# A change to a kernel

A Trainium2 kernel in raw Bass. Each change is traced through the code before it is run; then its result is given, and at the end why.

## The inputs

From the reference program:

~~~python
kernel_name = 'mk_conv_attn_hybrid_d4_conv_nchw384_r4_3f19fc'
~~~

The reference program's inputs, by name, type and shape:

~~~text
x: float32 [16, 96, 16, 16]
L0_conv_qkv_w: float32 [288, 96]
L0_conv_proj_w: float32 [96, 96]
L0_conv_proj_b: float32 [96]
L1_conv_Wq: float32 [96, 96]
L1_conv_Wk: float32 [96, 96]
L1_conv_Wv: float32 [96, 96]
L1_conv_head_w: float32 [6, 6]
L1_conv_gamma: float32 [6]
L1_conv_beta: float32 [6]
L1_conv_projW: float32 [96, 96]
L1_conv_projb: float32 [96]
L2_attn_w_attn: float32 [96, 288]
L2_attn_w_proj: float32 [96, 96]
L2_ffn_W1: float32 [384, 96]
L2_ffn_b1: float32 [384]
L2_ffn_W2: float32 [96, 384]
L2_ffn_b2: float32 [96]
L3_attn_qkv_w: float32 [288, 96]
L3_attn_qkv_b: float32 [288]
L3_attn_out_w: float32 [96, 96]
L3_attn_out_b: float32 [96]
L3_ffn_gate_w: float32 [96, 4]
L3_ffn_gate_b: float32 [4]
L3_ffn_w1: float32 [4, 96, 384]
L3_ffn_b1: float32 [4, 384]
L3_ffn_w2: float32 [4, 384, 96]
L3_ffn_b2: float32 [4, 96]
~~~

## The kernel

This version passes the check below. Parts that the changes do not touch are left out, as marked.

~~~python
import numpy as np
from contextlib import ExitStack
import concourse.bass as bass
from concourse import mybir
F32 = mybir.dt.float32
BF16 = mybir.dt.bfloat16
F32R = mybir.dt.float32r
ALU = mybir.AluOpType
ACT = mybir.ActivationFunctionType
AX = mybir.AxisListType
B, C, HH, WW = 16, 96, 16, 16
N = HH * WW
P = 128
NT = B * N // P
TPI = N // P
# ... lines 16 to 18 left out
NH, HD = 6, 16
# ... lines 20 to 29 left out
START = 1
# ... lines 31 to 43 left out
def columns(parts):
    at, where = 0, {}
# ... lines 46 to 65 left out
def hybrid_kernel(nc, x_d, w96_d, w128_d, out_d):
    ctx = ExitStack()
    with ctx:
        def sb(name, shape, dt=F32):
            return ctx.enter_context(nc.sbuf_tensor(name, shape, dt))
        sems = {}
        def sg(name):
            if name not in sems:
                sems[name] = ctx.enter_context(nc.semaphore(name))
            return sems[name]
        def own(l, what):
            return sg(f"l1_{what}" if l == 1 else f"causal_{what}")
        def upto(l, what, count):
            return own(l, what), count + (LOOP_ADDS[what] if l == 3 else 0)
        mix_d = nc.dram_tensor("l1_mix", [B, NH, N, HD], F32, kind="Internal").ap()
# ... lines 81 to 84 left out
        xn = sb("xn", [P, (B + 2) * N])
        tok_all = sb("tok", [P, TPI + NT, C])
        tok = tok_all[:, TPI:, :]
# ... lines 88 to 93 stand in the diff
        identb = sb("identb", [P, P], BF16)
        maskb = sb("maskb", [P, P], BF16)
# ... lines 96 to 100 left out
        kh = sb("kh", [P, 2, N])
        hl = sb("hl", [C, 2, 2, 2, N], F32R)
# ... lines 103 to 109 stand in the diff
        ots = sb("ots", [P, 2, N])
        onn = sb("onn", [P, 2, 4, C])
        w1hl = sb("w1hl", [P, 2, NE * HID], F32R)
        est = sb("est", [P, 2, TPI, NH, 6])
        esq = sb("esq", [P, TPI * NH, 2])
        ssq = sb("ssq", [P, 2, NH])
        var = sb("var", [P, 2, NH])
        eps = sb("eps", [P, 1])
        vsum = sb("vsum", [P, 2, C])
        sca = sb("sca", [P, 2, 2, NH])
# ... lines 120 to 122 left out
        ps = ctx.enter_context(nc.psum_tensor("ps", [P, 8, 512], F32))
        def wa(name, rows=P):
            a, b = C96[name]
            return w96[0:rows, a:b]
# ... lines 127 to 129 left out
        ident = wb("ident")
        def last_dim(ap, n):
            return ap.unsqueeze(ap.ndim).broadcast_to(list(ap.shape) + [n])
# ... lines 133 to 149 left out
        xsr = big[0:C, 2048:2048 + B * P].rearrange("p (i r) -> p i r", r=P)
        et = big[:, 4096:4096 + NH * 2 * N].rearrange("p (h x) -> p h x", h=NH)
# ... lines 152 to 175 left out
            return 6 if b == 0 else 7 if g == 0 else 5
        def ln3_place(g, b):
# ... lines 178 to 183 stand in the diff
        def blocks(l):
            return [(q, t) for t in range(TPI) for q in range(TPI) if l == 1 or t <= q]
        @block.sync
        def _(sp):
# ... lines 188 to 193 left out
            def stack(l, n, par):
                sp.wait_ge(*upto(l, "hi", n + 1))
                for t, (hq, hk) in enumerate(((0, 0), (0, 1), (1, 0), (1, 1))):
# ... lines 197 to 199 left out
                    for hh in range(2):
                        r0 = hh * 4 * HD + t * HD
                        sp.dma_start(qk[r0:r0 + HD, par, :, :, :].bitcast(F32),
                                     parts[hh * (C // 2):(hh + 1) * (C // 2)].bitcast(F32)).then_inc(own(l, f"stacked{par}"), 16)
            for m in range(B):
                sp.wait_ge(sg("l1_out"), m + 1)
                for q in range(TPI):
                    sp.dma_start(mix_d[m, :, q * P:(q + 1) * P, :].rearrange("g q d -> q g d"),
                                 on1[:, q, m + 1, :].rearrange("p (g d) -> p g d", d=HD)).then_inc(sg("l1_stored"), 16)
# ... lines 209 to 235 left out
        def _(pool):
            nc.gpsimd.memset(ones[:, :], 1.0).then_inc(sg("ones_set"), 1)
            nc.gpsimd.memset(l0_bd, 0.0).then_inc(sg("bd_zeroed"), 1)
            nc.gpsimd.memset(xn[:, B * N:], 1.0).then_inc(sg("pad_set"), 1)
# ... lines 240 to 247 left out
            pool.sem_inc(sg("zeroed"), START)
            for n, t in enumerate((qh[C:P], xn[C:P, 0:B * N], xb[C:P], kh[C:P], oc[C:P], vh[:, :, :, :, :], qk[:, :, :, :, :].bitcast(F32),
                      tok_all[:, 0:TPI, :], on_all[:, 0:TPI, :])):
                pool.wait_ge(sg("zeroed"), START + n)
                nc.gpsimd.memset(t, 0.0).then_inc(sg("zeroed"), 1)
            pool.wait_ge(sg("zeroed"), START + 9)
# ... lines 254 to 258 left out
            nc.gpsimd.tensor_copy(identb[:, :], ident).then_inc(sg("bf_consts"), 1)
            nc.gpsimd.tensor_copy(maskb[:, :], wb("mask")).then_inc(sg("bf_consts"), 1)
            pool.wait_ge(sg("pad_set"), 1)
            def stage(l, n, par):
                pool.wait_ge(sg("pad_set"), 1)
                nc.gpsimd.tensor_copy(xb[0:C, par, :], xn[0:C, bass.ds(n * N, N)]).then_inc(own(l, "xb"), 1)
# ... lines 265 to 270 left out
            def link(ins):
                chain[0] += 1
                ins.then_inc(sg("pool_chain"), 1)
                pool.wait_ge(sg("pool_chain"), chain[0])
            pool.sem_inc(sg("causal_normed"), DONE2)
            def normed_image(l, m, par):
                pool.wait_ge(*upto(l, "rs", m + 1))
                pool.wait_ge(*upto(l, "t_ps", m - 1 + DONE2))
                nc.gpsimd.tensor_copy(onn[:, par, 0:TPI, :], tok_all[:, bass.ds((m + 1) * TPI, TPI), :]).then_inc(own(l, "picked"), 1)
                x = onn[:, par, 0:TPI, :]
                pool.wait_ge(*upto(l, "picked", 2 * m + 1))
                nc.gpsimd.tensor_tensor(x, x, cmv[:, par, :, 0:1].broadcast_to([P, TPI, C]), ALU.subtract).then_inc(own(l, "picked"), 1)
                pool.wait_ge(*upto(l, "picked", 2 * m + 2))
                last = nc.gpsimd.tensor_tensor(x, x, last_dim(lnr[:, par, 0:TPI], C), ALU.mult)
# ... lines 285 to 304 stand in the diff
                link(nc.gpsimd.tensor_scalar(add, rs, -1.0 / N, None, ALU.mult))
                link(nc.gpsimd.tensor_tensor(add, add, wb("l1_beta"), ALU.add))
                nc.gpsimd.tensor_tensor(o, o, mid_dim(last_dim(rs, HD), 1, TPI), ALU.mult)
                link(nc.gpsimd.tensor_tensor(vo, vo, last_dim(add, HD), ALU.mult))
# ... lines 309 to 317 left out
            for l in (1, 2, 3):
                pool.wait_ge(sg("w96_loaded"), 16)
# ... lines 320 to 326 stand in the diff
                        pool.wait_ge(sg("l1_s_ps"), i * 3 + 3)
                        if i + 2 < B:
# ... lines 329 to 336 left out
                    for g in range(8):
                        normed_tokens(g)
                        if g < 2:
                            pool.wait_ge(sg("l2_xn"), 1)
                            pool.wait_ge(sg("l1_v_ps"), B)
# ... lines 342 to 363 left out
                if l == 1:
                    nc.gpsimd.tensor_copy(w1hl[:, 0, :], wa("f3_w1")).then_inc(sg("f3_whi"), 1)
                    pool.wait_ge(sg("f3_whi"), 1)
                    nc.gpsimd.tensor_tensor(w1hl[:, 1, :], wa("f3_w1"), w1hl[:, 0, :].bitcast(F32), ALU.subtract).then_inc(sg("f3_wlo"), 1)
                if l == 3:
                    pool.wait_ge(*upto(l, "et0", START + 3 * B))
                    pool.wait_ge(*upto(l, "et1", START + 3 * B))
                    pool.wait_ge(*upto(l, "added", B + 1 + START))
                if l == 2:
                    for step in F2_DVE:
                        if step[0] in "ay":
                            k, g = "ay".index(step[0]), int(step[1])
                            pool.wait_ge(sg(f"f2_amax{k}"), g + 1)
                            nc.gpsimd.partition_all_reduce(amax[:, 2 * k + 1, g:g + 1], amax[:, 2 * k, g:g + 1], P,
                                                           bass.bass_isa.ReduceOp.max).then_inc(sg(f"f2_gmax{k}"), 1)
# ... lines 379 to 390 left out
        def _(act):
            for name in ["l1_et0", "l1_et1", "causal_et1"]:
                act.sem_inc(sg(name), START)
# ... lines 394 to 415 left out
            def ln3_channels(g):
                for b in range(2):
                    bank, t, n = ln3_place(g, b)
                    act.wait_ge(sg("ln3_t_ps"), 2 * g + b + 1)
                    nc.scalar.activation(xn[0:C, t * P:(t + n) * P], ps[0:C, bank, 0:n * P], ACT.Copy).then_inc(sg("l3_xn"), 1)
# ... lines 421 to 424 left out
            def tokens_to_sbuf(g):
                act.wait_ge(sg("l0_xt_ps"), g + 1)
                nc.scalar.activation(l0_xt[:, g * 4:(g + 1) * 4, 0:C], ps[:, 4 + g % 4, 0:4 * C].rearrange("p (t c) -> p t c", c=C),
                                     ACT.Copy).then_inc(sg("l0_xt"), 1)
            def affinities_to_sbuf(g):
                act.wait_ge(sg("l0_at_ps"), g + 1)
                nc.scalar.activation(l0_at[:, g * 512:(g + 1) * 512], ps[0:B * M, 4 + g % 4, :], ACT.Copy).then_inc(sg("l0_at"), 1)
# ... lines 432 to 445 left out
            nc.scalar.activation(stft[:, :], ps[0:B * M, 0, P:P + C], ACT.Copy).then_inc(sg("l0_act"), 1)
            def copy_probs(l, k, h, hh):
                w = len(blocks(l)) * P
                act.wait_ge(*upto(l, "tr", TR0 + 2 * k + hh + 1))
                nc.scalar.activation(et[:, h, 0:w], ps[:, 4 + hh, 0:w], ACT.Copy).then_inc(own(l, f"et{hh}"), 1)
            def exps(l, k, kp, ke):
# ... lines 452 to 456 left out
                for hh in range(2):
                    for qc in range(TPI):
                        w = scores_cols(l, qc)
                        src = ps[:, 2 * kp + hh, qc * N:qc * N + w]
                        last = nc.scalar.activation(ee[:, ke, hh, qc, 0:w], src, ACT.Exp, bias=nmax[:, kp, hh, qc:qc + 1])
                    last.then_inc(own(l, "exp"), 1)
            def queries(l, n, par, m=0):
                act.wait_ge(*upto(l, "q_ps", n + 1))
                if l == 1:
# ... lines 466 to 468 left out
                    nc.scalar.activation(qs[:, :], ps[0:C, 7, 0:N], ACT.Copy, scale=QS).then_inc(sg("l1_q_sb"), 1)
                    nc.scalar.activation(kh[0:C, par, :], ps[0:C, 7, N:2 * N], ACT.Copy).then_inc(sg("l1_k_sb"), 1)
                    if n < 2:
                        act.wait_ge(sg("l1_q_sb"), n + 1)
                        act.wait_ge(sg("l0_out_ps"), 8)
                        for g in range(NH // 2, NH):
                            last = nc.scalar.activation(qh[0:C, par, g, :], qs[:, :], ACT.Copy, scale=wa("l1_hw", C)[:, g:g + 1])
                        last.then_inc(sg("l1_qmix_act"), 1)
                else:
                    if not isinstance(n, int) or n >= 2 or l == 3:
                        act.wait_ge(*upto(l, f"stacked{par}", m * STK))
                    nc.scalar.activation(hl[:, par, :, 0, :], ps[0:C, 7, :].rearrange("p (a t) -> p a t", a=2), ACT.Copy).then_inc(own(l, "hi"), 1)
            def binary_weights(g):
                act.wait_ge(sg("f2_z"), 1)
                n = HID // NG
                nc.scalar.activation(wa("f2_w1", C)[:, g * n:(g + 1) * n], wa("f2_w1", C)[:, g * n:(g + 1) * n], ACT.Sign,
# ... lines 485 to 487 left out
                nc.scalar.activation(v, v, ACT.Sign, bias=amax[:, 3, g:g + 1]).then_inc(sg("f2_w2s"), 1)
# ... lines 489 to 494 stand in the diff
            def deviation(l, m, par):
# ... lines 496 to 498 left out
                nc.scalar.activation(r, cmv[:, par, :, 1], ACT.Ln, bias=eps[:, :]).then_inc(own(l, "logs"), 1)
                act.wait_ge(*upto(l, "logs", m + 1))
                nc.scalar.activation(r, r, ACT.Exp, scale=-0.5).then_inc(own(l, "rs"), 1)
            logs = [0]
            def mixed_copy(g):
# ... lines 504 to 506 left out
                nc.scalar.activation(mixt[0:C, g % 2, :], ps[0:C, 4 + g % 2, :], ACT.Copy).then_inc(sg("l1_mt"), 1)
            def mixed_tokens(g):
                act.wait_ge(sg("l1_y_ps"), g + 1)
                nc.scalar.activation(tok[:, g * 4:(g + 1) * 4, :], ps[:, 2 + g % 2, 0:4 * C].rearrange("p (t c) -> p t c", c=C),
                                     ACT.Copy).then_inc(sg("l1_tok"), 1)
# ... lines 512 to 521 left out
            def normed_channels(g):
                act.wait_ge(sg("l1_t_ps"), g + 1)
                nc.scalar.activation(xn[0:C, g * 512:(g + 1) * 512], ps[0:C, g % 2, :], ACT.Copy).then_inc(sg("l2_xn"), 1)
            def inverse_root(i):
                m = i - 2
                if 0 <= m < B:
                    act.wait_ge(sg("l1_var"), m + 1)
                    rs = sca[:, m % 2, 0, :]
                    nc.scalar.activation(rs, var[:, m % 2, :], ACT.Ln).then_inc(sg("l1_logs"), 1)
# ... lines 531 to 533 left out
            for l in (1, 2, 3):
                if l == 1:
# ... lines 536 to 538 left out
                    act.wait_ge(sg("zeroed"), START + 9)
# ... lines 540 to 564 left out
                def unit(j, k, i):
                    u, par = j % 3, j // 3
                    if l > 1 and u == 2:
# ... lines 568 to 574 stand in the diff
                            queries(l, i + 2, par)
                    if l > 1 and u == 0:
                        queries(l, i + 2, par, i // 2 + 1 if isinstance(i, int) else it + 1)
                        if not isinstance(i, int) or i >= 2:
# ... lines 579 to 591 left out
                        unit(i % 2 * 3 + u, 3 * i + u, i)
                if l > 1:
# ... lines 594 to 601 stand in the diff
                    deviation(l, B - 1, 1)
                if l == 1:
# ... lines 604 to 618 left out
                if l == 2:
                    for step in F2_ACT:
                        g = int(step[1])
                        if step[0] == "c":
                            for b in range(2):
                                for j in range(NJ):
                                    act.wait_ge(sg("f2_y1_ps"), g * 6 + (b * NJ + j + 1))
                                    nc.scalar.activation(y1[:, j, g * GT + b * (GT // 2):g * GT + (b + 1) * (GT // 2)], ps[:, b * NJ + j, 0:GT // 2],
                                                         ACT.Copy).then_inc(sg("f2_y1"), 1)
# ... lines 628 to 631 left out
            for g in range(8):
                act.wait_ge(sg("xres_ps"), g + 1)
                nc.scalar.activation(xc[:, g * 512:(g + 1) * 512], ps[0:C, g % 4, :], ACT.Copy).then_inc(sg("xres"), 1)
            def split_high(t):
                if t >= 2:
                    act.wait_ge(sg("moe_h_ps"), NS * (t - 1))
                nc.scalar.activation(xhl[:, t % 2, 0, :], xn[:, t * 512:(t + 1) * 512], ACT.Copy).then_inc(sg("moe_xhi"), 1)
            act.wait_ge(*upto(3, "xn", B))
# ... lines 640 to 656 left out
        def _(pe):
# ... lines 658 to 660 left out
            mm = nc.tensor.matmul
            def group_means(name):
                lo, hi = GROUP[name]
                pe.wait_ge(sg("gn_mv"), NORM[name])
                mm(ps[0:C, SUMS_AT[name], lo:hi], wb("avg3", C), chmv[0:C, lo:hi, 0], start=True, stop=True).then_inc(sg("gn_mg"), 1)
            def group_squares(name):
                lo, hi = GROUP[name]
                pe.wait_ge(sg("gn_e"), NORM[name])
                mm(ps[0:C, SUMS_AT[name], B + lo:B + hi], wb("avg3", C), st[0:C, 1, lo:hi], start=True, stop=True).then_inc(sg("gn_vg"), 1)
# ... lines 670 to 690 left out
                    last = nc.tensor.transpose(ps[:, 4 + g % 4, t * C:(t + 1) * C], xn[0:C, a:a + P], wb("ident", C)[:, 0:C])
# ... lines 692 to 699 left out
            def super_out(g):
# ... lines 701 to 703 left out
                mm(ps[0:C, 7 - g % 4, :], stft[:, :], l0_at[:, g * 512:(g + 1) * 512], start=True, stop=True).then_inc(sg("l0_out_ps"), 1)
# ... lines 705 to 727 left out
            nc.tensor.transpose(ps[0:C, 0, 0:B * M], stok[:, 0:C], wb("ident", B * M)[:, 0:B * M]).then_inc(sg("l0_ps"), 1)
# ... lines 729 to 736 left out
            mm(ps[0:C, 1, 0:B * M * M], wb("sum12", C), pr[:, :, :, :], start=True, stop=True).then_inc(sg("l0_ps"), 1)
# ... lines 738 to 742 left out
            mm(ps[0:B * M, 0, P:P + C], s64[0:ONE + 1, 4, :], wa("l0_p", ONE + 1), start=True, stop=True).then_inc(sg("l0_ps"), 1)
# ... lines 744 to 754 left out
            def score_unit(l, par, u, kp, k):
# ... lines 756 to 762 left out
                else:
# ... lines 764 to 769 left out
                    for hh in range(2):
                        diag = ps[:, 2 * kp + hh, :].rearrange("p (b t) -> p b t", t=P)[:, 0::3, :]
                        last = mm(diag, identb[:, :], mid_dim(maskb[:, :], 1, TPI), start=False, stop=True)
                last.then_inc(own(l, "s_ps"), 1)
            def project_qk(l, n, par):
                if l == 1 or l == 3 and isinstance(n, int) and n < 2:
# ... lines 776 to 779 left out
                    x = xn[:, n * N:(n + 1) * N]
                else:
                    pe.wait_ge(*upto(l, "xb", n + 1))
                    x = xb[:, par, :]
# ... lines 784 to 789 stand in the diff
                for what in ("q_sb", "k_sb") if l == 1 else ("hi", "lo"):
                    if l == 1:
# ... lines 792 to 794 left out
            def project_v(l, n, par):
                for t in range(TPI):
                    x = xn[:, n * N + t * P:n * N + (t + 1) * P] if l == 1 or l == 3 and isinstance(n, int) and n < 2 else xb[:, par, t * P:(t + 1) * P]
                    last = mm(ps[:, 7, t * C:(t + 1) * C], x, wa(f"l{l}_v"), start=True, stop=True)
                last.then_inc(own(l, "v_ps"), 1)
            def outputs(l, i):
                pe.wait_ge(*upto(l, "ot", i + 2))
                for q in range(TPI):
                    for g in range(2):
                        a = (q * 2 + g) * C
                        last = nc.tensor.transpose(ps[:, 6, a:a + C], ots[0:C, g, q * P:(q + 1) * P], wb("ident", C)[:, 0:C])
                last.then_inc(own(l, "oq"), 1)
            def outputs_back(l, i):
                pe.wait_ge(*upto(l, "on", i + 2))
                for q in range(TPI):
                    last = nc.tensor.transpose(ps[0:C, 6, q * P:(q + 1) * P], ob[:, q, :], ident)
                last.then_inc(own(l, "oc_ps"), 1)
            def image_back(l, m, par):
                pe.wait_ge(*upto(l, "normed", m + 1 + DONE2))
                for t in range(TPI):
                    last = nc.tensor.transpose(ps[0:C, 7, TPI * C + t * P:TPI * C + (t + 1) * P], onn[:, par, t, :], ident)
                last.then_inc(own(l, "t_ps"), 1)
            def project_outputs(l, i):
                pe.wait_ge(*upto(l, "oc", i + 2))
# ... lines 819 to 824 stand in the diff
                    for r in range(3):
                        last = mm(ps[32 * r:32 * (r + 1), 6, g * N + q0:(g + 1) * N], vh[:, par, tc, 3 * g + r, :],
                                  et[:, 3 * g + r, tc * N:tc * N + N - q0], start=(tc == 0), stop=(tc == TPI - 1))
                return last
            def keys_ready(l, n, m, par):
                if l == 1:
                    pe.wait_ge(sg("l1_qmix"), n + 1)
                    pe.wait_ge(sg("l1_qmix_act"), min(n + 1, 2))
# ... lines 833 to 845 stand in the diff
                if g >= 2:
                    pe.wait_ge(sg("l1_mt"), g - 1)
                for t in range(4):
                    last = nc.tensor.transpose(ps[0:C, 4 + g % 2, t * P:(t + 1) * P], tok[:, g * 4 + t, :], ident)
                last.then_inc(sg("l1_mt_ps"), 1)
            def project_mixed(g):
# ... lines 852 to 854 left out
                for t in range(4):
                    a = (g * 4 + t) * P
                    y = ps[:, 2 + g % 2, t * C:(t + 1) * C]
                    mm(y, mixt[0:ONE + 1, g % 2, t * P:(t + 1) * P], wa("l1_p", ONE + 1), start=True, stop=False)
                    last = mm(y, xc[:, a:a + P], wb("ident", C)[:, 0:C], start=False, stop=True)
# ... lines 860 to 875 left out
            for l in (1, 2, 3):
# ... lines 877 to 880 left out
                if l == 3:
# ... lines 882 to 897 left out
                    mm(ps[0:C, 6, :], ident[:, 0:C], xn[:, B * N:(B + 2) * N], start=True, stop=True)
                    pe.wait_ge(sg("l3_xn"), 2 * NG)
                if l == 1:
# ... lines 901 to 905 left out
                    fill(8)
# ... lines 907 to 913 stand in the diff
                    group_means("gn1b")
                    group_squares("gn1b")
                    pe.wait_ge(sg("norm_ve"), NORM["gn1b"])
                def unit(j, k, i):
                    u, par = j % 3, j // 3
                    npar = 1 - par
                    if l > 1 or k + 2 < 3 * B:
# ... lines 921 to 927 stand in the diff
                    if l > 1 and u == 0:
                        pe.wait_ge(sg("causal_added"), i + (LOOP_ADDS["added"] if l == 3 else 0) + START)
                        project_qk(l, i + 2, par)
                    for hh in range(2):
                        if l > 1 and u == 2 and hh == 1:
                            pe.wait_ge(*upto(l, "v_sb", i + 2))
                            if not isinstance(i, int) or i >= 2:
                                image_back(l, i - 2, par)
                            project_outputs(l, i - 1)
                        pe.wait_ge(*upto(l, "exp", 2 * k + (hh + 1)))
                        pe.wait_ge(*upto(l, f"et{hh}", START + k))
                        for b, (qc, tc) in enumerate(blocks(l)):
                            last = nc.tensor.transpose(ps[:, 4 + hh, b * P:(b + 1) * P], ee[:, u, hh, qc, tc * P:(tc + 1) * P], ident)
                        last.then_inc(own(l, "tr"), 1)
                    if u == 0:
                        if l == 1:
                            if i + 2 < B:
# ... lines 945 to 956 stand in the diff
                            pe.wait_ge(sg("f2_wsum"), 2)
                            mm(ps[0:C, 7, 400:400 + NG], ones[0:C, 0:C], s64[0:C, 0, 0:NG], start=True, stop=True)
# ... lines 959 to 971 stand in the diff
                    pe.wait_ge(sg("et_set"), 1)
# ... lines 973 to 975 left out
                if l > 1:
# ... lines 977 to 988 stand in the diff
                    for g in range(11):
# ... lines 990 to 1004 stand in the diff
                        if g == 6:
                            parts_ready(2, 0)
                            project_v(2, 0, 0)
# ... lines 1008 to 1014 stand in the diff
                    score_unit(2, 0, 0, 0, 0)
# ... lines 1016 to 1028 left out
                if l == 3:
                    pe.wait_ge(*upto(l, "added", B + 1 + START))
                    image_back(l, B - 1, 1)
                if l > 1:
# ... lines 1033 to 1036 left out
                    pe.wait_ge(*upto(l, "added", B + 1 + START))
# ... lines 1038 to 1071 left out
            pe.wait_ge(*upto(3, "xn", B))
# ... lines 1073 to 1100 left out
            nc.tensor.transpose(ps[:, 0, P:2 * P], gate[:, 0, :, :].rearrange("p t e -> p (t e)"), ident).then_inc(sg("moe_gate_ps"), 1)
# ... lines 1102 to 1108 left out
        def _(dve):
            dve.sem_inc(sg("causal_et0"), START)
            dve.sem_inc(sg("causal_added"), START)
# ... lines 1112 to 1114 left out
            def link(ins):
                chain[0] += 1
                ins.then_inc(sg("dve_chain"), 1)
                dve.wait_ge(sg("dve_chain"), chain[0])
# ... lines 1119 to 1177 left out
            V.tensor_tensor(a0[:, :, :], lg, last_dim(st[:, 4, :], M), ALU.subtract).then_inc(sg("l0_dve"), 1)
# ... lines 1179 to 1203 left out
            V.tensor_tensor(pr_f, sc, last_dim(s64[0:C, 3, :], M), ALU.subtract).then_inc(sg("l0_dve"), 1)
# ... lines 1205 to 1227 left out
            def maxima(l, k, kp):
                dve.wait_ge(*upto(l, "s_ps", k + 1))
                if l == 1:
                    src = ps[:, 2 * kp:2 * kp + 2, :].rearrange("p h (q t) -> p (h q) t", q=TPI)
                    last = V.tensor_reduce(out=nmax[:, kp, :, :].rearrange("p h q -> p (h q)"), in_=src, axis=AX.X, op=ALU.max, negate=True)
# ... lines 1233 to 1236 left out
                last.then_inc(own(l, "max"), 1)
            def keys(l, n, par, m=0):
                if l > 1:
                    dve.wait_ge(*upto(l, "hi", n + 1))
                    if not isinstance(n, int) or n >= 2 or l == 3:
                        dve.wait_ge(*upto(l, f"stacked{par}", m * STK))
# ... lines 1243 to 1266 stand in the diff
                V.tensor_tensor(tv, ps[:, 7, 0:TPI * C].rearrange("p (t c) -> p t c", c=C), tv, ALU.add).then_inc(own(l, "added"), 1)
            def image_channels(l, m):
                dve.wait_ge(*upto(l, "t_ps", m + 1 + DONE2))
                V.tensor_copy(xn[0:C, bass.ds(m * N, N)], ps[0:C, 7, TPI * C:TPI * C + N]).then_inc(own(l, "xn"), 1)
            def image_stats(l, m, par):
                dve.wait_ge(*upto(l, "added", m + 2 + START))
                dve.wait_ge(*upto(l, "normed", m - 1 + DONE2))
                for t in range(TPI):
                    x = tok_all[:, bass.ds((m + 1) * TPI + t, 1), :].rearrange("p a c -> p (a c)")
                    last = V.bn_stats(cst[:, par, t, :], x)
                last.then_inc(own(l, "bn"), 1)
            def image_moments(l, m, par):
                for t in range(TPI):
                    last = V.bn_aggr(cmv[:, par, t, :], cst[:, par, t, :])
                last.then_inc(own(l, "stats"), 1)
            def variance(m):
                if 0 <= m < B:
# ... lines 1284 to 1291 stand in the diff
                token_stats(range(g * 4, g * 4 + 4)).then_inc(sg("l1_stats"), 1)
            n1, n2 = HID // NG, C // NG
            w2v = wb("f2_w2").rearrange("p (j o) -> p j o", j=NJ)
            def weight_sums():
                V.tensor_reduce(out=s64[0:C, 0, 0:NG], in_=wa("f2_w1", C)[:, 0:NG * n1].rearrange("p (g o) -> p g o", g=NG), axis=AX.X,
# ... lines 1297 to 1301 left out
            def weight_centres():
                dve.wait_ge(sg("f2_wtot"), 1)
                V.tensor_scalar(s64[0:C, 1, 0:NG], ps[0:C, 7, 400:400 + NG], -1.0 / (n1 * C), None, ALU.mult)
                V.tensor_scalar(amax[:, 3, :], ps[:, 7, 408:408 + NG], -1.0 / (n2 * HID), None, ALU.mult).then_inc(sg("f2_z"), 1)
                V.memset(wa("f2_w1", C)[:, NG * n1:HID], 0.0).then_inc(sg("f2_w1z"), 1)
# ... lines 1307 to 1315 left out
            for l in (1, 2, 3):
                if l == 1:
                    V.tensor_scalar(wa("l2_q"), wa("l2_q"), QS, None, ALU.mult).then_inc(sg("l2_wq"), 1)
                    V.tensor_scalar(wa("l3_q"), wa("l3_q"), QS, None, ALU.mult).then_inc(sg("l3_wq"), 1)
# ... lines 1320 to 1330 left out
                def unit(j, k, i):
                    u, par = j % 3, j // 3
                    npar = 1 - par
                    def copy_probs(hh):
                        w = len(blocks(l)) * P
                        dve.wait_ge(*upto(l, "tr", TR0 + 2 * k + hh + 1))
                        V.tensor_copy(et[:, 2 * u + hh, 0:w], ps[:, 4 + hh, 0:w]).then_inc(own(l, f"et{hh}"), 1)
# ... lines 1338 to 1360 left out
                    if l == 1:
# ... lines 1362 to 1364 left out
                        for hh in range(2):
                            for q in range(TPI):
                                last = V.bn_stats(est[:, par, q, 2 * u + hh, :], ee[:, u, hh, q, :])
# ... lines 1368 to 1370 left out
                    if l == 1 and i == 0 and u == 2:
                        total = st[0:C, 7, 0:B]
                        dve.wait_ge(sg("norm_shift"), NORM["gn1b"])
                        link(V.tensor_tensor(total, chmv[0:C, 0:B, 0], st[0:C, 5, 0:B], ALU.mult))
# ... lines 1375 to 1382 stand in the diff
                        if i + 1 < B:
# ... lines 1384 to 1390 left out
                            unit(j, it * 6 + j, it * 2 + j // 3)
# ... lines 1392 to 1399 stand in the diff
                if l == 3:
# ... lines 1401 to 1419 left out
                else:
                    dve.wait_ge(*upto(l, "added", B + 1 + START))
# ... lines 1422 to 1474 left out
            dve.wait_ge(*upto(3, "xn", B))
            for t in range(2):
                dve.wait_ge(sg("moe_xhi"), t + 1)
                V.tensor_tensor(xhl[:, t, 1, :], xn[:, t * 512:(t + 1) * 512], xhl[:, t, 0, :].bitcast(F32), ALU.subtract).then_inc(sg("moe_x"), 1)
# ... lines 1479 to 1482 left out
            V.tensor_tensor(gl, gp, last_dim(st[:, 0, :], NE), ALU.subtract).then_inc(sg("f3_gl"), 1)
# ... lines 1484 to 1509 left out
            V.tensor_tensor(by_expert, ge, last_dim(st[:, 1, :], NE), ALU.mult).then_inc(sg("f3_gate"), 1)
            def split_low(t):
                dve.wait_ge(sg("moe_xhi"), t + 1)
                V.tensor_tensor(xhl[:, t % 2, 1, :], xn[:, t * 512:(t + 1) * 512], xhl[:, t % 2, 0, :].bitcast(F32), ALU.subtract).then_inc(sg("moe_x"), 1)
# ... lines 1514 to 1588 left out
~~~

## The check

Each version is built for the chip and then run in the instruction-level simulator with its race detector on. The run must end, and the outputs must be finite and agree with the reference within bounds. A version can fail by a data race, a semaphore race, a deadlock, NaN or inf, wrong values, a read of memory that it has not written, or a refusal by the build. The simulator fills memory that was never written with NaN and refuses most reads of bytes that still belong to an earlier tile.

## Change 1, to the kernel above

~~~diff
--- before.py
+++ after.py
@@ -88,6 +88,7 @@
         on_all = sb("on", [P, TPI + NT, C])
         on = on_all[:, TPI:, :]
         on1 = on_all[:, :, :].rearrange("p (q i) c -> p q i c", q=TPI)
+        on1h = on_all[:, :, :].rearrange("p (q i) (h d) -> p q (i h) d", q=TPI, d=HD)
         big = sb("big", [P, NJ * NG * GT])
         big_at = nc.sbuf_base - NJ * NG * GT * 4
         ones = sb("ones", [P, P])
@@ -103,7 +104,8 @@
         qk = sb("qk", [P, 2, NH // 2, 2, N], F32R)
         vh = sb("vh", [P, 2, TPI, NH, 2 * HD])
         nmax = sb("nmax", [P, 2, 2, TPI])
-        orec = sb("orec", [P, B + 1, TPI, NH])
+        orec = sb("orec", [P, TPI, (B + 1) * NH])
+        crec = sb("crec", [P, TPI, NH])
         ob = sb("ob", [P, TPI, C])
         oc = sb("oc", [P, N])
         ee = sb("ee", [P, 3, 2, TPI, N])
@@ -178,6 +180,12 @@
             lo, hi = ln3_tiles(g)
             half = (hi - lo) // 2
             return (3 if g < NG - 1 else 4) + b, lo + b * half, half
+        def group_heads(n):
+            return [((m + 2) % 2, h) for m, h in (((4 * n + r) // NH, (4 * n + r) % NH) for r in range(4))]
+        def group_at(n):
+            return slice(4 * n + NH, 4 * n + NH + 4)
+        def groups_of(m):
+            return (NH * (m + 1) - 1) // 4 + 2
         block = ctx.enter_context(nc.Block())
         def scores_cols(l, qc):
             return N if l == 1 else P * (qc + 1)
@@ -285,20 +293,22 @@
                 last.then_inc(own(l, "normed"), 1)
             def square_sums(m):
                 pool.wait_ge(sg("l1_est"), TR0 + 3 * m + 3)
-                pool.wait_ge(sg("l1_orec"), m + 2)
+                pool.wait_ge(sg("l1_orec"), groups_of(m))
                 if m >= 2:
                     pool.wait_ge(sg("l1_ssq_ps"), m - 1)
                 e = est[:, m % 2].rearrange("p q h (s k) -> p (q h) s k", s=2)
-                rec = orec[:, m + 1, :, :].rearrange("p q h -> p (q h)")
+                rec = orec[:, :, (m + 1) * NH:(m + 2) * NH]
+                sums = esq[:, :, 0].rearrange("p (q h) -> p q h", q=TPI)
                 link(nc.gpsimd.tensor_tensor(esq[:, :, :], e[:, :, :, 1], e[:, :, :, 1], ALU.mult))
                 link(nc.gpsimd.tensor_scalar(esq[:, :, :], esq[:, :, :], float(N // 2), None, ALU.mult))
                 link(nc.gpsimd.tensor_tensor(esq[:, :, :], esq[:, :, :], e[:, :, :, 2], ALU.add))
                 link(nc.gpsimd.tensor_tensor(esq[:, :, 0], esq[:, :, 0], esq[:, :, 1], ALU.add))
-                link(nc.gpsimd.tensor_tensor(esq[:, :, 0], esq[:, :, 0], rec, ALU.mult))
-                link(nc.gpsimd.tensor_tensor(esq[:, :, 0], esq[:, :, 0], rec, ALU.mult))
+                link(nc.gpsimd.tensor_tensor(sums, sums, rec, ALU.mult))
+                link(nc.gpsimd.tensor_tensor(sums, sums, rec, ALU.mult))
                 nc.gpsimd.tensor_tensor(ssq[:, m % 2, :], esq[:, 0:NH, 0], esq[:, NH:, 0], ALU.add).then_inc(sg("l1_ssq"), 1)
             def scale_outputs(m):
                 pool.wait_ge(sg("l1_rs"), m + 1)
+                pool.wait_ge(sg("l1_added"), groups_of(m))
                 o = on1[:, :, m + 1, :].rearrange("p q (g d) -> p q g d", d=HD)
                 rs, add, vo = sca[:, m % 2, 0, :], sca[:, m % 2, 1, :], vsum[:, m % 2, :].rearrange("p (g d) -> p g d", d=HD)
                 link(nc.gpsimd.tensor_tensor(rs, rs, wb("l1_gamma"), ALU.mult))
@@ -320,7 +330,7 @@
                 if l == 1:
                     pool.wait_ge(sg("l0_res"), 8)
                     mix(l, 0, 0)
-                    nc.gpsimd.memset(et[:, 3:NH], 1.0).then_inc(sg("et_set"), 1)
+                    nc.gpsimd.memset(et[:, 2:NH], 1.0).then_inc(sg("et_set"), 1)
                     mix(l, 1, 1)
                 if l == 1:
                     for i in range(B):
@@ -489,6 +499,9 @@
             def outputs_to_sbuf(l, i):
                 act.wait_ge(*upto(l, "av", i + 2))
                 nc.scalar.activation(ots[0:C, :, :], ps[0:C, 6, :].rearrange("p (a t) -> p a t", a=2), ACT.Copy).then_inc(own(l, "ot"), 1)
+            def group_to_sbuf(n):
+                act.wait_ge(sg("l1_av"), n + 2)
+                nc.scalar.activation(ots[:, 0, :], ps[:, 6, 0:N], ACT.Copy).then_inc(sg("l1_ot"), 1)
             def outputs_by_channel(l, i):
                 act.wait_ge(*upto(l, "oc_ps", i + 2))
                 nc.scalar.activation(oc[0:C, :], ps[0:C, 6, 0:N], ACT.Copy).then_inc(own(l, "oc"), 1)
@@ -568,7 +581,9 @@
                         outputs_by_channel(l, i - 1)
                     if l > 1 or k + 1 < 3 * B:
                         exps(l, k + 1, (j + 1) % 2, (u + 1) % 3)
-                    if u == 0:
+                    if l == 1 and j % 2 == 0:
+                        group_to_sbuf(k // 2 - 1)
+                    if l > 1 and u == 0:
                         outputs_to_sbuf(l, i - 1)
                     if l == 1 and u == 1:
                         if i + 2 < B:
@@ -594,8 +609,10 @@
                     with act.Fori(1, B // 2) as it:
                         for j in range(6):
                             unit(j, it * 6 + j, it * 2 + j // 3)
-                outputs_to_sbuf(l, B - 1)
+                if l == 1:
+                    group_to_sbuf(3 * B // 2 - 1)
                 if l > 1:
+                    outputs_to_sbuf(l, B - 1)
                     deviation(l, B - 2, 0)
                     outputs_by_channel(l, B - 1)
                 if l == 3:
@@ -784,6 +801,8 @@
                 if not isinstance(n, int) or n >= 2:
                     pe.wait_ge(*upto(l, "v_sb", n - 1))
                     parts_ready(l, n - 1)
+                if l == 1 and n >= 5:
+                    pe.wait_ge(sg("l1_var"), n - 4)
                 mm(ps[0:C, 7, 0:N], wa(f"l{l}_q"), x, start=True, stop=True)
                 mm(ps[0:C, 7, N:2 * N], wa(f"l{l}_k"), x, start=True, stop=True).then_inc(own(l, "q_ps"), 1)
             def parts_ready(l, n):
@@ -819,6 +838,24 @@
                 for q in range(TPI):
                     last = mm(ps[:, 7, q * C:(q + 1) * C], oc[0:ONE + 1, q * P:(q + 1) * P], wa(f"l{l}_p", ONE + 1), start=True, stop=True)
                 last.then_inc(own(l, "out_ps"), 1)
+            def weigh_group(n):
+                for hh in range(2):
+                    pe.wait_ge(sg(f"l1_et{hh}"), START + 2 * n + 2)
+                if n >= 0:
+                    pe.wait_ge(sg("l1_ot"), n + 1)
+                    pe.wait_ge(sg("l1_v_sb"), min((4 * n + 3) // NH + 1, B))
+                for tc in range(TPI):
+                    for r, (par, h) in enumerate(group_heads(n)):
+                        last = mm(ps[32 * r:32 * (r + 1), 6, 0:N], vh[:, par, tc, h, :], et[:, h, tc * N:(tc + 1) * N],
+                                  start=(tc == 0), stop=(tc == TPI - 1))
+                last.then_inc(sg("l1_av"), 1)
+            def group_outputs(n):
+                pe.wait_ge(sg("l1_ot"), n + 2)
+                if n >= 0:
+                    pe.wait_ge(sg("l1_added"), n + 1)
+                for q in range(TPI):
+                    last = nc.tensor.transpose(ps[:, 6, N + q * P:N + (q + 1) * P], ots[:, 0, q * P:(q + 1) * P], ident)
+                last.then_inc(sg("l1_oq"), 1)
             def weigh_values(l, par, g):
                 for tc in range(TPI):
                     q0 = 0 if l == 1 or tc == 0 else P
@@ -833,13 +870,12 @@
                     pe.wait_ge(sg("l1_k_sb"), n + 1)
                 else:
                     pe.wait_ge(*upto(l, f"stacked{par}", (m + 1) * STK))
-            def output_sums(m, copied):
+            def output_sums(m):
                 if 0 <= m < B:
-                    pe.wait_ge(sg("l1_ot"), copied)
                     pe.wait_ge(sg("l1_ssq"), m + 1)
                     pe.wait_ge(sg("l1_xsum"), 1)
-                    mm(ps[:, 6, 4 * C:5 * C], xsr[:, m, :], wa("l1_v", C), start=True, stop=True)
-                    mm(ps[:, 6, 5 * C:5 * C + NH], ones[:, :], ssq[:, m % 2, :], start=True, stop=True).then_inc(sg("l1_ssq_ps"), 1)
+                    mm(ps[:, 7, N:N + C], xsr[:, m, :], wa("l1_v", C), start=True, stop=True)
+                    mm(ps[:, 7, N + C:N + C + NH], ones[:, :], ssq[:, m % 2, :], start=True, stop=True).then_inc(sg("l1_ssq_ps"), 1)
             def mixed_to_channels(g):
                 for par in range(2):
                     pe.wait_ge(sg(f"l1_mixed{par}"), 16 * (g + 1))
@@ -907,7 +943,6 @@
                     keys_ready(l, 0, 0, 0)
                     score_unit(l, 0, 0, 0, 0)
                     score_unit(l, 0, 1, 1, 1)
-                    mm(ps[0:C, 6, :], ident[:, 0:C], xn[:, B * N:(B + 2) * N], start=True, stop=True)
                     pe.wait_ge(sg("l1_v_sb"), 1)
                     project_qk(l, 1, 1)
                     pe.wait_ge(sg("l0_res"), 8)
@@ -921,7 +956,9 @@
                         if u == 1:
                             keys_ready(l, i + 1, (i + 1) // 2 if isinstance(i, int) else it + par, npar)
                         score_unit(l, par if u == 0 else npar, (u + 2) % 3, j % 2, k + 2)
-                    if u == 0:
+                    if l == 1 and j % 2 == 0:
+                        weigh_group(k // 2 - 1)
+                    if l > 1 and u == 0:
                         for hh in range(2):
                             pe.wait_ge(*upto(l, f"et{hh}", START + k))
                         weigh_values(l, npar, 1).then_inc(own(l, "av"), 1)
@@ -945,12 +982,13 @@
                                 project_qk(l, i + 2, par)
                         else:
                             outputs(l, i - 1)
+                    if l == 1 and j % 2 == 1:
+                        group_outputs(k // 2 - 1)
                     if u == 1:
-                        if l == 1:
-                            output_sums(i - 2, i + 1)
-                            outputs(l, i - 1)
                         if l > 1 or i + 2 < B:
                             parts_ready(l, i + 2)
+                        if l == 1:
+                            output_sums(i - 2)
                         if l > 1 or i + 1 < B:
                             project_v(l, i + 1, npar)
                         if l == 1 and i == 3:
@@ -959,13 +997,8 @@
                             mm(ps[:, 7, 408:408 + NG], ones[:, :], amax[:, 2, :], start=True, stop=True).then_inc(sg("f2_wtot"), 1)
                         if l > 1:
                             outputs_back(l, i - 1)
-                    if u == 2:
-                        if l == 1:
-                            pe.wait_ge(*upto(l, "added", i + 1))
-                            if i >= 2:
-                                pe.wait_ge(sg("l1_var"), i - 1)
-                        else:
-                            pe.wait_ge(*upto(l, "oc", i + 1))
+                    if l > 1 and u == 2:
+                        pe.wait_ge(*upto(l, "oc", i + 1))
                         pe.wait_ge(*upto(l, "v_sb", i + 1))
                         weigh_values(l, par, 0)
                 if l == 1:
@@ -977,12 +1010,15 @@
                     with pe.Fori(1, B // 2) as it:
                         for j in range(6):
                             unit(j, it * 6 + j, it * 2 + j // 3)
-                for hh in range(2):
-                    pe.wait_ge(*upto(l, f"et{hh}", START + 3 * B))
-                weigh_values(l, (B - 1) % 2, 1).then_inc(own(l, "av"), 1)
-                if l == 1:
-                    output_sums(B - 2, B + 1)
-                outputs(l, B - 1)
+                if l == 1:
+                    weigh_group(3 * B // 2 - 1)
+                    output_sums(B - 2)
+                    group_outputs(3 * B // 2 - 1)
+                else:
+                    for hh in range(2):
+                        pe.wait_ge(*upto(l, f"et{hh}", START + 3 * B))
+                    weigh_values(l, (B - 1) % 2, 1).then_inc(own(l, "av"), 1)
+                    outputs(l, B - 1)
                 if l == 1:
                     pe.wait_ge(sg("l1_exp"), 6 * B)
                     pe.wait_ge(sg("l1_max"), 3 * B)
@@ -990,15 +1026,15 @@
                         if g < 8:
                             mixed_to_channels(g)
                         if g == 2:
-                            pe.wait_ge(sg("l1_added"), B + 1)
                             pe.wait_ge(sg("l1_var"), B - 1)
-                            output_sums(B - 1, B + 1)
+                            output_sums(B - 1)
                         if 1 <= g < 9:
                             project_mixed(g - 1)
                         if g >= 3:
                             normed_back(g - 3)
                         if g == 5:
                             pe.wait_ge(sg("l2_wq"), 1)
+                            pe.wait_ge(sg("l1_var"), B)
                             parts_ready(1, B - 1)
                             pe.wait_ge(sg("l1_v_sb"), B)
                             project_qk(2, 0, 0)
@@ -1008,7 +1044,7 @@
                         if g == 7:
                             pe.wait_ge(sg("causal_v_sb"), 1)
                             project_qk(2, 1, 1)
-                    pe.wait_ge(sg("l1_var"), B)
+                    pe.wait_ge(sg("l1_added"), 3 * B // 2 + 1)
                     mm(ps[0:C, 6, :], ident[:, 0:C], xn[:, B * N:(B + 2) * N], start=True, stop=True)
                     pe.wait_ge(sg("l2_xn"), 8)
                     keys_ready(2, 0, 0, 0)
@@ -1243,24 +1279,27 @@
                     V.tensor_tensor(hl[:, par, :, 1, :], ps[0:C, 7, :].rearrange("p (a t) -> p a t", a=2), hl[:, par, :, 0, :].bitcast(F32), ALU.subtract).then_inc(own(l, "lo"), 1)
             def values(l, n, par):
                 dve.wait_ge(*upto(l, "v_ps", n + 1))
-                if not isinstance(n, int) or n > 0:
+                if l == 1 and n > 0:
+                    dve.wait_ge(sg("l1_av"), groups_of(n - 2))
+                if l > 1 and (not isinstance(n, int) or n > 0):
                     dve.wait_ge(*upto(l, "av", n))
                 src = ps[:, 7, 0:TPI * C].rearrange("p (t h d) -> p t h d", t=TPI, d=HD)
                 V.tensor_copy(vh[:, par, :, :, 0:HD], src).then_inc(own(l, "v_sb"), 1)
+            def normalise_group(n):
+                dve.wait_ge(sg("l1_oq"), n + 2)
+                src = ps[:, 6, N:2 * N].rearrange("p (q h d) -> p q h d", q=TPI, d=2 * HD)
+                rec = orec[:, :, group_at(n)]
+                V.reciprocal(rec, src[:, :, :, HD]).then_inc(sg("l1_orec"), 1)
+                dve.wait_ge(sg("l1_orec"), n + 2)
+                V.tensor_tensor(on1h[:, :, group_at(n), :], src[:, :, :, 0:HD], last_dim(rec, HD), ALU.mult).then_inc(sg("l1_added"), 1)
             def normalise_outputs(l, i):
                 dve.wait_ge(*upto(l, "oq", i + 2))
                 src = ps[:, 6, 0:4 * C].rearrange("p (q h d) -> p q h d", q=TPI, d=2 * HD)
-                at = i + 1 if isinstance(i, int) else bass.ds(i + 1, 1)
-                rec = orec[:, at, :, :] if isinstance(i, int) else orec[:, at, :, :].rearrange("p a q h -> p (a q) h")
-                V.reciprocal(rec, src[:, :, :, HD]).then_inc(own(l, "orec"), 1)
+                V.reciprocal(crec[:, :, :], src[:, :, :, HD]).then_inc(own(l, "orec"), 1)
                 dve.wait_ge(*upto(l, "orec", i + 2))
                 for q in range(TPI):
-                    if l > 1:
-                        dst = ob[:, q, :]
-                    else:
-                        dst = on1[:, q, at, :] if isinstance(i, int) else on1[:, q, at, :].rearrange("p a c -> p (a c)")
-                    last = V.tensor_tensor(dst.rearrange("p (h d) -> p h d", d=HD), src[:, q, :, 0:HD], last_dim(rec[:, q, :], HD), ALU.mult)
-                last.then_inc(own(l, "on" if l > 1 else "added"), 1)
+                    last = V.tensor_tensor(ob[:, q, :].rearrange("p (h d) -> p h d", d=HD), src[:, q, :, 0:HD], last_dim(crec[:, q, :], HD), ALU.mult)
+                last.then_inc(own(l, "on"), 1)
             def add_outputs(l, i):
                 dve.wait_ge(*upto(l, "out_ps", i + 2))
                 tv = tok_all[:, bass.ds(i * TPI + TPI, TPI), :]
@@ -1284,8 +1323,8 @@
                     dve.wait_ge(sg("l1_ssq_ps"), m + 1)
                     if m >= 2:
                         dve.wait_ge(sg("l1_out"), m - 1)
-                    V.tensor_copy(vsum[:, m % 2, :], ps[:, 6, 4 * C:5 * C])
-                    V.tensor_scalar(var[:, m % 2, :], ps[:, 6, 5 * C:5 * C + NH], 1.0 / (N * N), 1e-5 - 1.0 / (N * N),
+                    V.tensor_copy(vsum[:, m % 2, :], ps[:, 7, N:N + C])
+                    V.tensor_scalar(var[:, m % 2, :], ps[:, 7, N + C:N + C + NH], 1.0 / (N * N), 1e-5 - 1.0 / (N * N),
                                     ALU.mult, ALU.add).then_inc(sg("l1_var"), 1)
             def mixed_stats(g):
                 dve.wait_ge(sg("l1_tok"), g + 1)
@@ -1375,8 +1414,9 @@
                         link(V.tensor_tensor(total, total, st[0:C, 6, 0:B], ALU.add))
                         link(V.tensor_scalar(total, total, float(N), None, ALU.mult))
                         V.tensor_copy(xsr, last_dim(total, P)).then_inc(sg("l1_xsum"), 1)
+                    if l == 1 and j % 2 == 1:
+                        normalise_group(k // 2 - 1)
                     if l == 1 and u == 1:
-                        normalise_outputs(l, i - 1)
                         variance(i - 2)
                         if i == 3:
                             weight_centres()
@@ -1392,8 +1432,10 @@
                 if l > 1:
                     dve.wait_ge(*upto(l, "bn", B - 1))
                     image_moments(l, B - 2, 0)
-                normalise_outputs(l, B - 1)
+                if l == 1:
+                    normalise_group(3 * B // 2 - 1)
                 if l > 1:
+                    normalise_outputs(l, B - 1)
                     dve.wait_ge(*upto(l, "out_ps", B + 1))
                     image_channels(l, B - 2)
                     add_outputs(l, B - 1)
~~~

### Trace

1. The hunks in order.
- `on1h`: a view of `on_all` as [P, 2, 102, 16].
- `orec` becomes [P, 2, 102]; `crec` is new, [P, 2, 6].
- `group_heads`, `group_at`, `groups_of`: four heads per group, n = -1..23.
- Pool: `square_sums` and `scale_outputs` wait on `l1_orec` and `l1_added` by group; the `et` memset starts at head 2.
- ACT: `group_to_sbuf` copies bank 6, columns 0:256, to `ots[:, 0, :]`.
- PE: `project_qk` waits on `l1_var`; `weigh_group` writes bank 6 0:256, `group_outputs` bank 6 256:512; `output_sums` moves to bank 7 256:358 without its `l1_ot` wait. The bank 6 fill goes, along with the `added` and `l1_var` waits at u == 2. Tail waits are moved, and the one for `l1_added` is renumbered.
- DVE: `values` waits on `l1_av`; `normalise_group` reads bank 6 256:512; `variance` reads bank 7 256:358.

2. Indices. Group -1 covers 4n+r = -4..-1, so heads 2..5 of parity 1, slice 2:6. Group 1 covers heads 4, 5 of image 0 and 0, 1 of image 1, slice 10:14. Group 23 gives slice 98:102, the exact end. In `on1h` an image steps 96 elements and a head 16, so (i h) has one stride. Source, reciprocal and destination all have shape [P, 2, 4(, 16)]. These are legal.

3. First reads. Group -1 needs `et` heads 2..5, and `memset(et[:, 2:NH], 1.0)` covers them, gated by `et_set`. Parity 1 of `vh` is zeroed by Pool; its ones column is set in lines left out. The old code read heads 3..5 of it there. The removed fill supplied bank 6 rows that no product wrote; now four 32-row products cover all 128 rows. No unwritten read is found.

4. Counts. `groups_of(0)` = 5//4+2 = 3, reached after group 1. `groups_of(15)` = 95//4+2 = 25, reached after group 23, since group n raises its counters to n+2. `square_sums(m)` needs group (6m+5)//4, normalised in unit 2n+3: unit 5 for m = 0, unit 7 for m = 1. `output_sums(m)` comes in unit 3m+7, later than both. For m = 14 the group is 22, normalised in unit 47, before the tail. No cycle here.

5. Values. `values(2)` waits for `l1_av` 3, which is group 1 in unit 4; `project_v(2)` is in that same unit and `weigh_group` stands before it. `values(3)` waits for 4, group 2, unit 6; the projection is in unit 7. `values(4)` waits for 6, group 4, unit 10, the unit of its projection. `weigh_group(1)` needs `l1_v_sb` 2, from unit 1. Group 22 needs 16, from unit 43. No deadlock here either.

6. Is `et` overwritten early? Group n, in unit 2n+2, reads the heads of units 2n and 2n+1. Unit 2n+3 overwrites those of 2n, but its copy waits for `tr` of unit 2n+3, and PE issues those transposes after `weigh_group(n)`. The Trainium skill states that matmuls complete in program order. That closes it.

7. `ots`. `group_outputs(n)` waits `l1_ot` n+2. `group_to_sbuf(n+1)` waits `l1_av` n+3, incremented by matmuls that PE runs after the transposes of n. Ordered both ways.

8. Bank 6. May PE write it while DVE reads? `weigh_group(n)` waits for `et` START+2n+2 and `l1_ot` n+1, then writes `ps[32r.., 6, 0:N]`. `normalise_group(n - 1)` reads `ps[:, 6, N:2 * N]` in DVE unit 2n+1. Its completion is `l1_added` n+1, which PE waits for inside the units only in `group_outputs(n)`, a unit later. The `et` wait covers copies of unit 2n+1; whether those precede `normalise_group` on DVE lies in left-out lines. If they do, nothing orders the read before PE's write. Columns are disjoint, but the PSUM page of the Trainium skill makes the hazard one of bank and 32-partition quadrant: TensorE writing beside a VectorE read at disjoint columns collides. The old code waited for `added` at u == 2 before its next product. Strongly suspect, with one unseen condition.

9. Bank 7, unit u == 1, first at i = 2, k = 7. PE runs `parts_ready(1, 4)`, then `output_sums(0)`, whose last product into `ps[:, 7, N + C:N + C + NH]` increments `l1_ssq_ps` to 1. Next is `project_v(1, 3, 1)`: its printed body has no wait and writes `ps[:, 7, t * C:(t + 1) * C]`, bank 7, all partitions. DVE in `variance(0)` waits only `l1_ssq_ps` 1, then copies `ps[:, 7, N:N + C]` and scales `ps[:, 7, N + C:...]`.

10. Does any edge separate them? PE's next wait for the variance is `if l == 1 and n >= 5: pe.wait_ge(sg("l1_var"), n - 4)` in `project_qk(5)`, unit 9, after `project_v(3)`. In the other direction DVE would need `l1_v_ps` 4 before `variance(0)`. No such wait stands between `normalise_group` and `variance(i - 2)` or in the printed reads; one in the left-out earlier part of the unit would order it, but nothing printed supplies it. As printed, four `project_v` row sets are issued right behind the increment that releases DVE.

11. The same at a middle trip: i = 8, `output_sums(6)` then `project_v(9)`, `variance(6)` released by `l1_ssq_ps` 7. It repeats through i = 14. At i = 15 no `project_v` follows, and the tail's causal projection waits for `l1_var` B.

12. Was this covered before? The sums lay in bank 6, and `outputs(l, i - 1)` followed them there. DVE waited for its `oq` in `normalise_outputs(l, i - 1)` before `variance(i - 2)`, so PE was past its bank 6 writes, and `l1_var` was awaited before the next ones. `output_sums(B - 1)` waited for `l1_added` B+1 though its columns 384:486 missed the outputs' 0:384, and `image_channels(l, B - 2)` at the tail waits for `out_ps` before reading other columns of bank 7. The old order kept engines apart by bank; the new order keeps them apart by column only.

13. Remaining places. The weight products at bank 7, columns 400:405 and 408:413, miss 256:358. `mm(ps[0:C, 6, :])` after the mixing waits for `l1_added` 25, the last group. `crec` is written and read by DVE behind the `orec` wait. `scale_outputs` waits for the group covering its image, so `on1` is ready. Nothing further fails.

14. Weighing. Arithmetic, counts and byte ranges hold together, so wrong values or deadlock look unlikely. The fault met is a PSUM bank conflict: VectorE's variance reads of bank 7 against TensorE's `project_v` from i = 2, and likely bank 6 reads against `weigh_group` even earlier. The forecast is a race report. The doubt is the left-out DVE lines and whether the two accesses are seen as concurrent.

Verdict before the run: it fails with a data race (chance of passing: 29 in 100).

### Result

The version failed with a data race.

~~~text
PsumBankConflict: PSUM bank conflict (core 0): PE WRITE(ps) and the earlier DVE READ(ps) both use PSUM bank 6, partitions 0-31, and nothing orders them: the earlier instruction is DVE instruction #133 and engine PE is only synchronized with DVE instructions through #123.
Prior Instruction I-7793 : DVE Reciprocal wait:S[l1_oq]>=1 out=[dt.float32@orec_set+2:[[204, 128], [102, 2], [1, 4]]] in=[dt.float32@ps_set+3344:[[4096, 128], [32, 8]]]  update:S[l1_orec]++1
Current Instruction I-3719 :  PE Matmult wait:S[l1_v_sb]>=1 out=[dt.float32@ps_set+3072:[[4096, 32], [1, 256]]] in=[dt.float32@big_set+4096:[[11520, 128], [1, 256]], dt.float32@vh_set:[[768, 128], [1, 32]]] start_tensor_calc=True stop_tensor_calc=False tile_size=(128, 32) tile_position=(0, 0) 
~~~

## Trying a fix

Step 8 found it. In bank 6, PE's `weigh_group(0)` product (after `l1_v_sb` 1) meets DVE #133, the `Reciprocal` of `normalise_group(-1)`; PE knows DVE only through #123. PE must await `l1_added` n + 1 first. Steps 9 and 10's bank 7 gap needs `l1_var` i - 1.

~~~diff
--- before.py
+++ after.py
@@ -844,4 +844,5 @@
                 if n >= 0:
                     pe.wait_ge(sg("l1_ot"), n + 1)
+                    pe.wait_ge(sg("l1_added"), n + 1)
                     pe.wait_ge(sg("l1_v_sb"), min((4 * n + 3) // NH + 1, B))
                 for tc in range(TPI):
@@ -990,4 +991,6 @@
                         if l == 1:
                             output_sums(i - 2)
+                            if i >= 2:
+                                pe.wait_ge(sg("l1_var"), i - 1)
                         if l > 1 or i + 1 < B:
                             project_v(l, i + 1, npar)
~~~

Group n - 1 leaves `l1_added` at n + 1 after both DVE reads, and its transposes precede `weigh_group(n)` on PE, so bank 6 is ordered without a cycle. The second wait holds `project_v` and the weight products until `variance(i - 2)` has read bank 7. The risk is a deadlock if left-out DVE or Pool lines want `project_v(i + 1)` before that variance, or another bank conflict hidden in the tail. A pass is likelier. Chance of passing: 77 in 100.

The patched version passed the check.

The run confirms that both waits together pass the simulator; the patched version was not run on a chip. The `l1_added` wait cures the bank 6 fault; the one left in `group_outputs` is redundant. The `l1_var` hunk was not tested alone, and at i = 15 no `project_v` follows it. Given up is the overlap of these PE writes with DVE's reads. Bank 7 might instead be mended in DVE, by a wait before `variance` for the `l1_v_ps` count of that `project_v` and, at i = 3, for `f2_wtot`; left-out lines could bear on it.

## Why change 1 failed

The rule comes from the Trainium skill's PSUM page: two engines must be ordered on one bank and 32-partition quadrant, even at disjoint columns. Before the change, PE waited at u == 2 for `l1_added` i + 1 and, from i = 2, for `l1_var` i - 1 before its next product into bank 6.

A run on the chip can go wrong: that page reports `PSUM_COLLISION` and mostly wrong reader data when a TensorE write and a VectorE read overlap in time. Whether they overlap here was not run.

The trace in hindsight. Step 8 decided it: it names the exact pair, and the message settles its doubt about the left-out DVE lines.

Step 14 ranks wrongly: "The fault met is a PSUM bank conflict: VectorE's variance reads of bank 7". Bank 6 was met, in unit 2.
Step 3: "bank 6 rows that no product wrote"; the old products covered rows 0:96, as the fill did. What the fill supplied was columns 0:256, which `weigh_values` had not yet written when unit 0 had run it only with g = 1.
Step 10: "four `project_v` row sets"; TPI = 2, so two products.
Step 12: "keeps them apart by column only"; `group_outputs` still waited for `l1_added`, and `weigh_group` for `l1_ot`.
Step 13: "Nothing further fails", resting on columns that "miss 256:358". At i = 3 the weight products share bank 7 with `variance(1)`, whose printed waits do not include `f2_wtot`.

The bank 7 faults are likely, and no run reported them. The patched version closes both, since its `l1_var` wait stands before `project_v` and the weight products. Steps 8 and 10 leaned on left-out DVE lines.

To carry over. When a change splits one PSUM bank by columns between two of TensorE, VectorE and ScalarE, check that a chain of waits orders each access after the other engine's earlier access anywhere in that bank and quadrant, and that a reader released by one matmul is ordered with later matmuls into the same bank and quadrant.
